# A change to a kernel

A Trainium2 kernel in raw Bass. Each change is traced through the code before it is run; then its result is given, and at the end why.

## The inputs

From the reference program:

~~~python
kernel_name = 'mk_recurrent_d1_jaxref_r8_dd72ae'
_drawn_inputs = setup_inputs
def setup_inputs(seed: int=0):
    np.random.seed(seed)
    _w = jnp.asarray
    def _L0_attn_setup():
        import jax, jax.numpy as jnp
        import numpy as np
        DIM = 512
        N_HEADS = 32
        HEAD_DIM = DIM // N_HEADS
        key = jax.random.key(seed)
        k0, k1, k2, k3, k4 = jax.random.split(key, 5)
        B, T = (2, 256)
        x = jax.random.normal(k0, (B, T, DIM), dtype=jnp.float32)
        s = 1.0 / np.sqrt(DIM)
        wq = jax.random.normal(k1, (DIM, DIM), dtype=jnp.float32) * s
        wk = jax.random.normal(k2, (DIM, HEAD_DIM), dtype=jnp.float32) * s
        wv = jax.random.normal(k3, (DIM, HEAD_DIM), dtype=jnp.float32) * s
        wo = jax.random.normal(k4, (DIM, DIM), dtype=jnp.float32) * s
        return {'x': x, 'wq': wq, 'wk': wk, 'wv': wv, 'wo': wo}
    _L0_attn_in = _L0_attn_setup()
    def _L0_ffn_setup():
        import jax, jax.numpy as jnp
        import numpy as np
        DIM = 512
        HID = 1376
        R = 16
        SCALING = 32.0 / 16.0
        def _lora_linear(x, w, a, b):
            base = jnp.einsum('bsd,od->bso', x, w)
            low = jnp.einsum('bsr,or->bso', jnp.einsum('bsd,rd->bsr', x, a), b)
            return base + low * SCALING
        key = jax.random.key(seed)
        ks = jax.random.split(key, 10)
        s_in = 1.0 / np.sqrt(DIM)
        s_hid = 1.0 / np.sqrt(HID)
        return {'x': jax.random.normal(ks[0], (4, 256, DIM), jnp.float32), 'w1': jax.random.normal(ks[1], (HID, DIM), jnp.float32) * s_in, 'w3': jax.random.normal(ks[2], (HID, DIM), jnp.float32) * s_in, 'w2': jax.random.normal(ks[3], (DIM, HID), jnp.float32) * s_hid, 'lora_A1': jax.random.normal(ks[4], (R, DIM), jnp.float32) * s_in, 'lora_B1': jax.random.normal(ks[5], (HID, R), jnp.float32) * 0.02, 'lora_A3': jax.random.normal(ks[6], (R, DIM), jnp.float32) * s_in, 'lora_B3': jax.random.normal(ks[7], (HID, R), jnp.float32) * 0.02, 'lora_A2': jax.random.normal(ks[8], (R, HID), jnp.float32) * s_hid, 'lora_B2': jax.random.normal(ks[9], (DIM, R), jnp.float32) * 0.02}
    _L0_ffn_in = _L0_ffn_setup()
    _d = {'L0_attn_x': _L0_attn_in['x'], 'L0_attn_wq': _L0_attn_in['wq'], 'L0_attn_wk': _L0_attn_in['wk'], 'L0_attn_wv': _L0_attn_in['wv'], 'L0_attn_wo': _L0_attn_in['wo'], 'L0_ffn_w1': _L0_ffn_in['w1'], 'L0_ffn_w3': _L0_ffn_in['w3'], 'L0_ffn_w2': _L0_ffn_in['w2'], 'L0_ffn_lora_A1': _L0_ffn_in['lora_A1'], 'L0_ffn_lora_B1': _L0_ffn_in['lora_B1'], 'L0_ffn_lora_A3': _L0_ffn_in['lora_A3'], 'L0_ffn_lora_B3': _L0_ffn_in['lora_B3'], 'L0_ffn_lora_A2': _L0_ffn_in['lora_A2'], 'L0_ffn_lora_B2': _L0_ffn_in['lora_B2']}
    _x0 = _d['L0_attn_x']
    _d['L0_attn_x'] = jax.random.normal(jax.random.fold_in(jax.random.key(seed), 1), (4, 256, 512), dtype=_x0.dtype)
    del _x0
    return _d
def setup_inputs(seed=0):
    import zlib
    import numpy as np
    out = dict(_drawn_inputs(seed))
    spreads = {}
    factors = {'L0_ffn_lora_A1': 4.384,
     'L0_ffn_lora_B1': 4.384,
     'L0_ffn_lora_A3': 3.008,
     'L0_ffn_lora_B3': 3.193,
     'L0_ffn_lora_A2': 3.146,
     'L0_ffn_lora_B2': 3.193}
    for name, (base, spread) in spreads.items():
        noise = np.random.default_rng([zlib.crc32(name.encode()), seed]).standard_normal(out[name].shape)
        drawn = base * np.exp(spread * noise) if base else spread * noise
        out[name] = jnp.asarray(drawn.astype(out[name].dtype))
    for name, factor in factors.items():
        out[name] = (out[name] * factor).astype(out[name].dtype)
    return out
~~~

## The kernel

This version passes the check below. Parts that the changes do not touch are left out, as marked.

~~~python
from contextlib import ExitStack
import numpy as np
import concourse.bass as bass
from concourse import mybir
F32 = mybir.dt.float32
F32R = mybir.dt.float32r
ALU = mybir.AluOpType
ACT = mybir.ActivationFunctionType
AX = mybir.AxisListType
P = 128
BATCH, SEQ, DIM = 4, 256, 512
TOK = BATCH * SEQ
HALF = TOK // 2
HID, RANK = 1376, 16
HEADS, HDIM = 32, 16
DT = DIM // P
HT = -(-HID // P)
HLAST = HID - (HT - 1) * P
LORA_SCALE = 2.0
LN_EPS = 1e-5
SCORE_SCALE = float(HDIM) ** -0.5
NEG = -1.0e30
UNITS = BATCH * HEADS // 8
RAW_RING = 4
AUX0, AUX_RING = 4, 4
KV_ROWS = 6 * HDIM + HDIM
Q_DMAS = 12
M_DMAS = 4
LROWS = 3 * RANK
UPPER = 64
LORA_TILES = [(0, 1), (1, 5), (5, HT)]
KROWS = 100
WARM_UP = 4
PER_SLOT = 10
def hid_rows(t):
    return P if t < HT - 1 else HLAST
def unit(u):
    return u // 8, (u % 8) // 2, u % 2
def plan():
    def hidden(n):
        t, i = n // 16, n % 16
        group = [("ffn1", t, i)]
        if t + 1 < HT:
            group += {3: [("ba", "w13", 2 * t + 2)], 7: [("ba", "w13", 2 * t + 3)]}.get(i, [])
            if t + 2 == HT and 8 <= i < 12:
                group.append(("w", "lora2", i - 8))
        else:
            group += {1: [("ba", "w2", 0)], 4: [("ba", "w2", 1)], 7: [("ba", "w2", 2)],
                      10: [("ba", "w2", 3)], 12: [("gsplit", 0, 0)], 14: [("gsplit", 0, 1)]}.get(i, [])
        return group
    def down(half):
        for k in range(HT):
            ahead = []
            if half == 0 and k + 4 < HT:
                ahead.append(("ba", "w2", k + 4))
            n = half * HT + k + 2
            if n < 2 * HT:
                ahead.append(("gsplit", n // HT, n % HT))
            if half == 0 and k >= HT - 4:
                ahead += [("w", "wo", k - HT + 4), ("osplit", 0, k - HT + 4)]
            if half == 1 and 1 <= k < 5:
                ahead.append(("osplit", 1, k - 1))
            if half == 1 and 4 <= k < 8:
                ahead.append(("wo", 1, k - 4))
            if half == 0 and k < 2:
                order = [(0, 0), (0, 1)] if k == 0 else [(1, 0), (1, 1), (0, 2), (0, 3), (1, 2), (1, 3)]
            elif half == 0 or k < HT - 4:
                order = [(k, d) for d in range(DT)]
            else:
                order = []
            yield ahead
            for kk, d in order:
                yield [("ffn2", half, kk, d)]
        if half == 1:
            for d in range(DT):
                yield [("ffn2", 1, k, d) for k in range(HT - 4, HT)] + [("fin", 1, d)]
    steps = [("stats", 0), ("ln", 0), ("w", "wkv", 0), ("lora", 0), ("xt", 0), ("xt", 1), ("xt", 2), ("xt", 3)]
    steps += [("xlo", i) for i in range(4)]
    steps += [("w", "wq", 0), ("kv", 0), ("stats", 1), ("ba", "w13", 0), ("ba", "w13", 1), ("klo", 0),
              ("q", 0), ("ln", 1)]
    for n in range(8):
        steps += hidden(n)
        steps += {0: [("xt", 4)], 1: [("xt", 5), ("xlo", 4)], 2: [("xt", 6), ("xlo", 5), ("lora", 1)],
                  3: [("xt", 7), ("xlo", 6)], 4: [("xlo", 7)], 6: [("lora", 2)]}.get(n, [])
    steps += [("kv", 1), ("klo", 1), ("vt", 0), ("vt", 1)]
    main = [hidden(n) for n in range(8, 16 * HT)] + [x for x in down(0) if x]
    at = 0
    for s in range(UNITS + 2):
        a, b, c = s, s - 1, s - 2
        for k in range(PER_SLOT):
            steps += main[at]
            at += 1
            if a < UNITS:
                steps += {0: [("max", a, 0)], 1: [("max", a, 1)], 2: [("max", a, 2)],
                          3: [("max", a, 3)], 4: [("max", a, 4)], 5: [("max", a, 5)],
                          8: [("mrow", a)]}.get(k, [])
            if 0 <= c < UNITS:
                steps += {1: [("pv", c)], 4: [("olt", c)], 8: [("ot", c)]}.get(k, [])
            if 0 <= b < UNITS:
                steps += {2: [("exp", b, 0)], 3: [("exp", b, 1)], 4: [("exp", b, 2)],
                          5: [("exp", b, 3)], 6: [("exp", b, 4)], 7: [("exp", b, 5)]}.get(k, [])
            if s % 2 == 0 and s // 2 + 1 < UNITS // 2:
                if k == 2 and s // 2 + 1 < 4:
                    steps.append(("w", "wq", s // 2 + 1))
                if k == 8:
                    steps.append(("q", s // 2 + 1))
    for group in main[at:]:
        steps += group
    steps += [("wo", 0, d) for d in range(DT)] + [("fin", 0, d) for d in range(DT)]
    for group in down(1):
        steps += group
    return steps
AUX_JOBS = {"xt", "kv", "vt", "ba", "q", "max", "mrow", "exp", "pv", "olt", "ot", "wo"}
def number(steps, kinds):
    return {s: n for n, s in enumerate(s for s in steps if s[0] in kinds)}
def mixed_block_kernel(nc, x, xT, wq, wkv, wo, w13T, w2T, A13, B13, lora2, consts, outT):
    steps = plan()
    aux_no = number(steps, AUX_JOBS)
    aux_steps = list(aux_no)
    split_no = number(steps, {"w", "ba"})
    merged_no = number(steps, {"ba"})
    fin_no = number(steps, {"fin"})
    raw_steps = [s for s in steps if s[0] in ("w", "ba", "fin")]
    raw_no = {s: n for n, s in enumerate(raw_steps)}
    with ExitStack() as ctx:
        def sb(name, shape, dt=F32):
            return ctx.enter_context(nc.sbuf_tensor(name, shape, dt))
        def sem(name):
            return ctx.enter_context(nc.semaphore(name))
        bank = [ctx.enter_context(nc.psum_tensor(f"bank{i}", [P, 512], F32)) for i in range(8)]
        ident = sb("ident", [P, P])
        mask_sel = sb("mask_sel", [P, 2 * P + 2])
        mask = mask_sel[:, 0:2 * P]
        sel = mask_sel[:, 2 * P:2 * P + 2]
        lora_b = sb("lora_b", [P, HT, 2, P], F32R)
        lora_a = sb("lora_a", [P, DIM], F32R)
        raw = sb("raw", [P, RAW_RING, 512])
        weff = sb("weff", [P, 2, 512])
        xsplit = sb("xsplit", [P, 2, DT, TOK], F32R)
        wq_s = sb("wq_s", [P, 4, 2, 512], F32R)
        w13 = sb("w13", [P, 2, 2, 2, 512], F32R)
        g = sb("g", [P, HT, TOK])
        u_t = sb("u_t", [P, 2, 512])
        qsplit = sb("qsplit", [P, 2, 2, 512], F32R)
        stack = [sb(f"stack{i}", [P, 4, 512], F32R) for i in range(2)]
        wkv_s = stack[1][:, 0:2, 0:DT * KV_ROWS].rearrange("p s (c m) -> p s c m", c=DT)
        kst = sb("kst", [P, 2, TOK], F32R)
        vext = sb("vext", [P, 8, 32])
        rowmax = sb("rowmax", [P, 2, 4, 2])
        mrow = sb("mrow", [16, SEQ])
        msplit = sb("msplit", [P, 2, 4, 4], F32R)
        p0 = sb("p0", [P, 2, 2, 2, SEQ])
        p1 = sb("p1", [P, 2, 4, P])
        ol = sb("ol", [P, 512])
        rden = sb("rden", [P, 2, 2, 4])
        on = sb("on", [P, 2, P])
        oT = sb("oT", [P, 4, TOK])
        stats = sb("stats", [P, 8, 6])
        mv = sb("mv", [P, 8, 2])
        lnv = sb("lnv", [P, 5, 8])
        warm = sb("warm", [P, 1])
        y = p0[:].rearrange("p a e b q -> p (a e b q)").rearrange("p (n t) -> p n t", n=4)
        const_in = sem("const_in")
        mask_in = sem("mask_in")
        k_rows_ready = sem("k_rows_ready")
        a13_in = sem("a13_in")
        b13_in = [sem(f"b13_in{i}") for i in range(len(LORA_TILES))]
        x_in = [sem(f"x_in{i}") for i in range(8)]
        raw_in = [sem(f"raw_in{i}") for i in range(RAW_RING)]
        q_moved = [sem(f"q_moved{i}") for i in range(2)]
        y_out = [sem(f"y_out{i}") for i in range(4)]
        aux_filled = sem("aux_filled")
        warm_ready = sem("warm_ready")
        lora_hi = sem("lora_hi")
# ... lines 175 to 178 left out
        xn_ready = sem("xn_ready")
        xhi_ready = sem("xhi_ready")
        xlo_ready = sem("xlo_ready")
        kv_copied = sem("kv_copied")
        k_hi = sem("k_hi")
# ... lines 184 to 188 left out
        w_hi = sem("w_hi")
        w_lo = sem("w_lo")
        h_ready = sem("h_ready")
        tanh_done = sem("tanh_done")
# ... lines 193 to 212 left out
        def x_tile(i):
            return g[:, 7 + i // 2, (i % 2) * 512:(i % 2) * 512 + 512]
        def xn_tile(i):
            return g[:, 3 + i // 2, (i % 2) * 512:(i % 2) * 512 + 512]
        kv_rows = g[0:KV_ROWS, 2, :]
        oT_flat = oT[:].rearrange("p o t -> p (o t)")
        b_raw = oT_flat[:, 0:HT * 2 * P].rearrange("p (t w m) -> p t w m", t=HT, w=2)
# ... lines 220 to 223 left out
        def wait_read(eng, step):
            kind, *at = step
            last_reader = {
                "xt": lambda i: (xlo_ready, i + 1),
                "kv": lambda half: (k_ready, half + 1),
                "vt": lambda half: (v_ready, half + 1),
                "ba": lambda name, i: (merged, merged_no[step] + 1),
                "q": lambda k: (q_lo, k + 1),
                "max": lambda u, k: (max_done, 6 * u + k + 1),
# ... lines 233 to 236 left out
                "ot": lambda u: (oT_ready, u + 1),
                "wo": lambda half, d: (s_read, DT * half + d + 1),
            }
            eng.wait_ge(*last_reader[kind](*at))
        def wait_filled(eng, step):
            eng.wait_ge(aux_filled, aux_no[step] + 1)
        def aux(step):
            return bank[AUX0 + aux_no[step] % AUX_RING]
        def split_dst(step, part):
            _, name, i = step
            if name == "wkv":
                return wkv_s[:, part]
            if name == "wq":
                return wq_s[:, i, part, :]
            if name == "wo":
                return stack[part][:, i, :]
            if name == "lora2":
                rows = slice(0, LROWS) if part == 0 else slice(2 * RANK, LROWS) if i < 3 else slice(0, RANK)
                return lora_b_flat[rows, i * 512:i * 512 + lora2_cols(i)]
            if name == "w2":
                if i < 4:
                    return wq_s[0:hid_rows(i), i, part, :]
                j = i - 4
                return xsplit[0:hid_rows(i), part, j // 2, (j % 2) * 512:(j % 2) * 512 + 512]
            t, h = i // 2, i % 2
            return w13[:, t % 2, :, part, 2 * h * P:2 * (h + 1) * P].rearrange("p w (c m) -> p c w m", c=2)
        def lora2_cols(i):
            return min(512, HID - i * 512) if i < 3 else DIM
        def split_src(step, part):
            kind, name, i = step
            if kind == "ba":
                tile = weff[:, merged_no[step] % 2, :]
            else:
                tile = raw[:, raw_no[step] % RAW_RING, :]
            if name == "wkv":
                return tile[:, 0:DT * KV_ROWS].rearrange("p (c m) -> p c m", c=DT)
            if name == "w13":
                return tile.rearrange("p (c w m) -> p c w m", c=2, w=2)
            if name == "w2":
                return tile[0:hid_rows(i)]
            if name == "lora2":
                rows = slice(0, LROWS) if part == 0 else slice(2 * RANK, LROWS) if i < 3 else slice(0, RANK)
                return tile[rows, 0:lora2_cols(i)]
            return tile
        def g_entry(half, k, part):
            n = (half * HT + k) % 4
            return w13[0:hid_rows(k), (n // 2 + 1) % 2, n % 2, part, :]
        def g_src(half, k):
            return g[0:hid_rows(k), k, half * HALF:(half + 1) * HALF]
        def s_tile(half, d):
            return g[:, d, half * HALF:(half + 1) * HALF]
        def o_hi_tile(o):
            return kst[:, o // 2, (o % 2) * 512:(o % 2) * 512 + 512]
        def o_lo_tile(o):
            return qsplit[:, o // 2, o % 2, :]
        block = ctx.enter_context(nc.Block())
        @block.sync
        def _(sp):
            def load_x(i):
                sp.dma_start(x_tile(i), x[i * P:(i + 1) * P, :]).then_inc(x_in[i], 16)
            def load_raw(step):
                n = raw_no[step]
                if n >= RAW_RING:
                    old = raw_steps[n - RAW_RING]
                    if old[0] == "w":
                        sp.wait_ge(w_lo, split_no[old] + 1)
                    elif old[0] == "ba":
                        sp.wait_ge(merged, merged_no[old] + 1)
                    else:
                        sp.wait_ge(y_ready, fin_no[old] + 1)
                kind, name, i = step
                tile = raw[:, n % RAW_RING, :]
                if kind == "fin":
                    half, d = name, i
                    src = xT[d * P:(d + 1) * P, half * HALF:(half + 1) * HALF]
                    dst = tile
                elif name == "wkv":
                    src, dst = wkv, tile[:, 0:DT * KV_ROWS]
                elif name == "wq":
                    src, dst = wq[i], tile
                elif name == "wo":
                    src, dst = wo[i * P:(i + 1) * P, :], tile
                elif name == "w2":
                    src, dst = w2T[i * P:i * P + hid_rows(i), :], tile[0:hid_rows(i)]
                elif name == "lora2":
                    cols = lora2_cols(i)
                    src, dst = lora2[:, i * 512:i * 512 + cols], tile[0:LROWS, 0:cols]
                else:
                    src, dst = w13T[i], tile
                sp.dma_start(dst, src).then_inc(raw_in[n % RAW_RING], 16)
            def move_queries(k):
                sp.wait_ge(q_lo, k + 1)
                if k >= 2:
                    wait_filled(sp, ("exp", 2 * (k - 2) + 1, 5))
                for blk, part in enumerate((0, 1, 0)):
                    for j in range(4):
                        sp.dma_start(stack[k % 2][32 * blk:32 * blk + 32, j, :].bitcast(F32),
                                     qsplit[32 * j:32 * j + 32, k % 2, part, :].bitcast(F32)
                                     ).then_inc(q_moved[k % 2], 16)
            def move_maxima(u):
                b2 = u % 2
                sp.wait_ge(mrow_ready, u + 1)
                for j in range(4):
                    sp.dma_start(stack[(u // 2) % 2][96:100, j, b2 * SEQ:(b2 + 1) * SEQ].bitcast(F32),
                                 mrow[4 * j:4 * j + 4, :]).then_inc(m_moved, 16)
            for i in range(4):
                load_x(i)
            sp.dma_start(ident[:], consts[:, 0:P]).then_inc(const_in, 16)
            def load_B13(part):
                t0, t1 = LORA_TILES[part]
                sp.dma_start(b_raw[:, t0:t1], B13[:, t0:t1]).then_inc(b13_in[part], 16)
            load_raw(raw_steps[0])
            load_B13(0)
            sp.dma_start(a_raw, A13).then_inc(a13_in, 16)
            load_raw(raw_steps[1])
            sp.dma_start(mask_sel[:], consts[:, P:3 * P + 2]).then_inc(mask_in, 16)
            load_raw(raw_steps[2])
            load_raw(raw_steps[3])
            for i in range(4, 8):
                load_x(i)
            load_B13(1)
            load_B13(2)
            for step in steps:
                if step in raw_no and raw_no[step] + RAW_RING < len(raw_steps):
                    load_raw(raw_steps[raw_no[step] + RAW_RING])
                if step[0] == "q":
                    move_queries(step[1])
                if step[0] == "mrow":
                    move_maxima(step[1])
                if step[0] == "fin":
                    _, half, d = step
                    sp.wait_ge(y_ready, fin_no[step] + 1)
                    sp.dma_start(outT[d * P:(d + 1) * P, half * HALF:(half + 1) * HALF],
                                 y[:, d, :]).then_inc(y_out[d], 16)
            for d in range(DT):
                sp.wait_ge(y_out[d], 32)
        @block.tensor
        def _(pe):
            def take_bank(step):
                n = aux_no[step]
                if n >= AUX_RING:
                    wait_read(pe, aux_steps[n - AUX_RING])
                return aux(step)
            def three_passes(out, w_parts, m_parts, start, stop):
                pe.matmul(out, w_parts[0], m_parts[0], start=start, stop=False)
                pe.matmul(out, w_parts[0], m_parts[1], start=False, stop=False)
                return pe.matmul(out, w_parts[1], m_parts[0], start=False, stop=stop)
            def x_parts(c, half):
                return [xsplit[:, part, c, half * HALF:(half + 1) * HALF] for part in (0, 1)]
            def xt(step):
                i = step[1]
                ps = take_bank(step)
                pe.wait_ge(xn_ready, i + 1)
                for c in range(DT):
                    mm = pe.transpose(ps[:, c * P:(c + 1) * P], xn_tile(i)[:, c * P:(c + 1) * P], ident[:])
                mm.then_inc(aux_filled, 1)
            def kv(step):
                half = step[1]
                ps = take_bank(step)
                pe.wait_ge(w_lo, split_no[("w", "wkv", 0)] + 1)
                pe.wait_ge(xlo_ready, 4 * (half + 1))
                for c in range(DT):
                    mm = three_passes(ps[0:KV_ROWS, :], [wkv_s[:, part, c, :] for part in (0, 1)],
                                      x_parts(c, half), c == 0, c == DT - 1)
                mm.then_inc(aux_filled, 1)
            def vt(step):
                half = step[1]
                ps = take_bank(step)
                pe.wait_ge(kv_copied, half + 1)
                for i in range(4):
                    t0 = half * HALF + i * P
                    mm = pe.transpose(ps[:, i * KV_ROWS:(i + 1) * KV_ROWS], kv_rows[:, t0:t0 + P],
                                      ident[0:KV_ROWS, 0:KV_ROWS])
                mm.then_inc(aux_filled, 1)
            def ba(step):
                _, name, i = step
                ps = take_bank(step)
                if name == "w2":
                    pe.wait_ge(w_lo, split_no[("w", "lora2", 3)] + 1)
                    m = hid_rows(i)
                    mm = pe.matmul(ps[0:m, :], a2[:, i * P:i * P + m], b2T, start=True, stop=True)
                else:
                    t, h = i // 2, i % 2
                    part = [t in range(*p) for p in LORA_TILES].index(True)
                    pe.wait_ge(lora_lo, 2 * part + 4)
                    rows = UPPER + LROWS
                    for c in range(2):
                        mm = pe.matmul(ps[:, c * 2 * P:(c + 1) * 2 * P],
                                       lora_a[0:rows, (2 * h + c) * P:(2 * h + c + 1) * P],
                                       lora_b[0:rows, t, :, :], start=True, stop=True)
                mm.then_inc(aux_filled, 1)
            def q(step):
                half, o, _ = unit(2 * step[1])
                ps = take_bank(step)
                pe.wait_ge(w_lo, split_no[("w", "wq", o)] + 1)
                for c in range(DT):
                    mm = three_passes(ps[:, :], [wq_s[:, o, part, c * P:(c + 1) * P] for part in (0, 1)],
                                      x_parts(c, half), c == 0, c == DT - 1)
                mm.then_inc(aux_filled, 1)
            def ffn1(step):
                _, t, i = step
                half, w, c = i // 8, (i // 4) % 2, i % 4
                m = hid_rows(t)
                if i == 0:
                    pe.wait_ge(w_lo, split_no[("ba", "w13", 2 * t)] + 1)
                if i == 2:
                    pe.wait_ge(w_lo, split_no[("ba", "w13", 2 * t + 1)] + 1)
                if t == 0 and i % 8 == 0:
                    pe.wait_ge(xlo_ready, 4 * (half + 1))
                if c == 0 and t >= 1:
                    pe.wait_ge(gate_done, 2 * (t - 1) + half + 1)
                ps = bank[2 * half + w]
                mm = three_passes(ps[0:m, :], [w13[:, t % 2, w, part, c * P:c * P + m] for part in (0, 1)],
                                  x_parts(c, half), c == 0, c == DT - 1)
                if c == DT - 1:
                    mm.then_inc(h_ready, 1)
            def causal_scores(step):
                _, u, k = step
                half, o, b2 = unit(u)
                kcol = (2 * half + b2) * SEQ
                st = stack[(u // 2) % 2]
                ps = take_bank(step)
                if k == 0:
                    pe.wait_ge(q_moved[(u // 2) % 2], 16 * Q_DMAS * (u // 4 + 1))
                    if u == 0:
                        pe.wait_ge(k_ready, 2)
                if k < 4:
                    mm = pe.matmul(ps[:, :], st[0:96, k, b2 * SEQ + P:b2 * SEQ + 2 * P],
                                   kst[0:96, :, kcol:kcol + SEQ], start=True, stop=True)
                else:
                    for n in range(2):
                        mm = pe.matmul(ps[:, 256 * n:256 * n + 256],
                                       st[0:96, 2 * (k - 4) + n, b2 * SEQ:b2 * SEQ + P],
                                       kst[0:96, :, kcol:kcol + P], start=True, stop=True)
                mm.then_inc(aux_filled, 1)
            def max_rows(step):
                u = step[1]
                ps = take_bank(step)
                pe.wait_ge(m_ready, u + 1)
                for qt in range(2):
                    mm = pe.transpose(ps[0:16, qt * P:(qt + 1) * P],
                                      msplit[:, qt].rearrange("p j r -> p (j r)").bitcast(F32), ident[:])
                mm.then_inc(aux_filled, 1)
            def shifted_scores(step):
                _, u, k = step
                half, o, b2 = unit(u)
                kcol = (2 * half + b2) * SEQ
                st = stack[(u // 2) % 2]
                ps = take_bank(step)
                if u == 0 and k == 0:
                    pe.wait_ge(k_rows_ready, 2)
                if k == 0:
                    pe.wait_ge(m_moved, 16 * M_DMAS * (u + 1))
                if k < 2:
                    mm = pe.matmul(ps[:, :], kst[0:KROWS, k, kcol + P:kcol + 2 * P],
                                   st[0:KROWS, :, b2 * SEQ + P:b2 * SEQ + 2 * P], start=True, stop=True)
                else:
                    pp, e = (k - 2) // 2, (k - 2) % 2
                    mm = pe.matmul(ps[:, :], kst[0:KROWS, e, kcol:kcol + P],
                                   st[0:KROWS, 2 * pp:2 * pp + 2, b2 * SEQ:(b2 + 1) * SEQ],
                                   start=True, stop=True)
                mm.then_inc(aux_filled, 1)
            def pv(step):
                u = step[1]
                half, o, b2 = unit(u)
                kt = 2 * (2 * half + b2)
                ps = take_bank(step)
                if u == 0:
                    pe.wait_ge(v_ready, 2)
                pe.wait_ge(p_masked, 3 * (u + 1))
                for j in range(4):
                    pe.matmul(ps[32 * j:32 * j + 32, :], vext[:, kt, :], p0[:, j // 2, :, j % 2, :],
                              start=True, stop=False)
                for j in range(4):
                    out = ps[32 * j:32 * j + 32, :].rearrange("p (e q) -> p e q", e=2)[:, :, P:2 * P]
                    mm = pe.matmul(out, vext[:, kt + 1, :], p1[:, :, j, :], start=False, stop=True)
                mm.then_inc(aux_filled, 1)
            def olt(step):
                u = step[1]
                ps = take_bank(step)
                pe.wait_ge(ol_ready, u + 1)
                for n in range(4):
                    mm = pe.transpose(ps[:, n * P:(n + 1) * P], ol[:, n * P:(n + 1) * P], ident[:])
                mm.then_inc(aux_filled, 1)
            def ot(step):
                u = step[1]
                ps = take_bank(step)
                pe.wait_ge(on_ready, u + 1)
                for qt in range(2):
                    mm = pe.transpose(ps[:, qt * P:(qt + 1) * P], on[:, qt, :], ident[:])
                mm.then_inc(aux_filled, 1)
            def ffn2(step):
                _, half, k, d = step
                m = hid_rows(k)
                if half == 0 and k == 0 and d % 2 == 0:
                    pe.wait_ge(gate_done, 2 * HT - 1 + d // 2)
                if d == 0:
                    pe.wait_ge(g_lo, half * HT + k + 1)
                    if half == 0:
                        pe.wait_ge(w_lo, split_no[("ba", "w2", k)] + 1)
                if k == 0 and half == 1:
                    pe.wait_ge(f_read, d + 1)
                w = [split_dst(("ba", "w2", k), part)[:, d * P:(d + 1) * P] for part in (0, 1)]
                mm = three_passes(bank[d][:, :], w, [g_entry(half, k, part) for part in (0, 1)],
                                  k == 0, k == HT - 1)
                if k == HT - 1:
                    mm.then_inc(f_ready, 1)
                elif d == DT - 1:
                    mm.then_inc(f_step, 1)
            def out_proj(step):
                _, half, d = step
                ps = take_bank(step)
                if d == 0:
                    pe.wait_ge(o_lo, 4 * (half + 1))
                    pe.wait_ge(w_lo, split_no[("w", "wo", 3)] + 1)
                for o in range(4):
                    mm = three_passes(ps[:, :], [stack[part][:, o, d * P:(d + 1) * P] for part in (0, 1)],
                                      [o_hi_tile(o), o_lo_tile(o)], o == 0, o == 3)
                mm.then_inc(aux_filled, 1)
# ... lines 556 to 558 left out
            pe.wait_ge(const_in, 16)
            do = {"xt": xt, "kv": kv, "vt": vt, "ba": ba, "q": q, "ffn1": ffn1, "max": causal_scores,
                  "mrow": max_rows, "exp": shifted_scores, "pv": pv, "olt": olt, "ot": ot,
                  "ffn2": ffn2, "wo": out_proj}
            for step in steps:
                if step[0] in do:
                    do[step[0]](step)
        @block.scalar
        def _(act):
            def split_weight(step):
                kind, name, i = step
                if kind == "ba":
                    act.wait_ge(merged, merged_no[step] + 1)
                else:
                    n = raw_no[step]
                    act.wait_ge(raw_in[n % RAW_RING], 16 * (n // RAW_RING + 1))
                if name == "w13" and i >= 4:
                    act.wait_ge(h_ready, 4 * (i // 2 - 1))
                if name == "lora2" and i == 0:
                    wait_filled(act, ("ba", "w13", 2 * HT - 1))
                if name == "w2" and i == 0:
                    wait_filled(act, ("q", UNITS // 2 - 1))
                if name == "w2" and i == 4:
                    act.wait_ge(h_ready, 4 * HT)
                if name == "wo" and i == 0:
                    wait_filled(act, ("exp", UNITS - 1, 5))
                nc.scalar.copy(split_dst(step, 0), split_src(step, 0)).then_inc(w_hi, 1)
            def split_lora(part):
                t0, t1 = LORA_TILES[part]
                if part == 0:
                    act.wait_ge(a13_in, 16)
                    nc.scalar.copy(lora_a[:], a_raw).then_inc(lora_hi, 1)
                act.wait_ge(b13_in[part], 16)
                nc.scalar.copy(lora_b[:, t0:t1], b_raw[:, t0:t1]).then_inc(lora_hi, 1)
            act.wait_ge(warm_ready, 1)
            nc.scalar.activation(warm[:], u_t[:, 0, 0:1], ACT.Sqrt)
            for step in steps:
                kind = step[0]
                if kind == "stats":
                    h = step[1]
                    act.wait_ge(var_ready, h + 1)
                    nc.scalar.activation(lnv[:, 4, 4 * h:4 * h + 4], lnv[:, 0, 4 * h:4 * h + 4],
                                         ACT.Sqrt).then_inc(std_ready, 1)
                elif kind == "lora":
                    split_lora(step[1])
                elif kind in ("w", "ba"):
                    split_weight(step)
                elif kind == "xt":
                    i = step[1]
                    wait_filled(act, step)
                    nc.scalar.copy(xsplit[:, 0, :, i * P:(i + 1) * P],
                                   aux(step)[:].rearrange("p (c t) -> p c t", c=DT)).then_inc(xhi_ready, 1)
                elif kind == "kv":
                    half = step[1]
                    wait_filled(act, step)
                    nc.scalar.copy(kv_rows[:, half * HALF:(half + 1) * HALF],
                                   aux(step)[0:KV_ROWS, :]).then_inc(kv_copied, 1)
                    if half == 0:
                        act.wait_ge(mask_in, 16)
# ... lines 618 to 641 left out
                elif kind == "exp":
                    _, u, k = step
                    wait_filled(act, step)
                    if k == 0 and u >= 1:
                        wait_filled(act, ("pv", u - 1))
                    if k < 2:
# ... lines 648 to 658 left out
                elif kind == "ot":
# ... lines 660 to 662 left out
                    nc.scalar.copy(oT[:, o, t0:t0 + SEQ], aux(step)[:, 0:SEQ]
                                   ).then_inc(oT_ready, 1)
                elif kind == "gsplit":
                    _, half, k = step
                    n = half * HT + k
# ... lines 668 to 672 left out
                    elif n - 4 == HT - 1:
                        act.wait_ge(f_ready, DT)
                    else:
                        act.wait_ge(f_step, n - 4)
                    nc.scalar.copy(g_entry(half, k, 0), g_src(half, k)).then_inc(g_hi, 1)
                elif kind == "osplit":
                    _, half, o = step
                    act.wait_ge(oT_ready, UNITS if half else UNITS // 2)
                    if o == 0:
                        if half == 0:
                            wait_filled(act, ("exp", UNITS - 1, 5))
                        else:
                            wait_filled(act, ("wo", 0, DT - 1))
                    nc.scalar.copy(o_hi_tile(o), oT[:, o, half * HALF:(half + 1) * HALF]).then_inc(o_hi, 1)
                elif kind == "wo":
                    wait_filled(act, step)
                    nc.scalar.activation(s_tile(*step[1:]), aux(step)[:], ACT.Copy, scale=0.5
                                         ).then_inc(s_read, 1)
                elif kind == "fin":
                    _, half, d = step
                    n = fin_no[step]
# ... lines 694 to 699 left out
        def _(dve):
            links = [0]
            def link(ins):
                links[0] += 1
                ins.then_inc(chain, 1)
                dve.wait_ge(chain, links[0])
            def statistics(h):
                for i in range(4 * h, 4 * h + 4):
                    dve.wait_ge(x_in[i], 16)
                    last = nc.vector.bn_stats(stats[:, i, :], x_tile(i))
                link(last)
                for i in range(4 * h, 4 * h + 4):
                    last = nc.vector.bn_aggr(mv[:, i, :], stats[:, i, :])
                link(last)
                cols = slice(4 * h, 4 * h + 4)
                nc.vector.tensor_scalar(lnv[:, 0, cols], mv[:, cols, 1], LN_EPS, None,
                                        ALU.add).then_inc(var_ready, 1)
# ... lines 717 to 732 left out
            link(nc.vector.memset(vext[:, :, HDIM:HDIM + 1], 1.0))
            for step in steps:
                kind = step[0]
                if kind == "stats":
                    statistics(step[1])
                elif kind == "ln":
                    layernorm(step[1])
                elif kind == "xlo":
                    i = step[1]
                    step = ("xt", i)
                    wait_filled(dve, step)
                    dve.wait_ge(xhi_ready, i + 1)
                    nc.vector.tensor_tensor(xsplit[:, 1, :, i * P:(i + 1) * P],
                                            aux(step)[:].rearrange("p (c t) -> p c t", c=DT),
                                            xsplit[:, 0, :, i * P:(i + 1) * P].bitcast(F32),
                                            ALU.subtract).then_inc(xlo_ready, 1)
                elif kind == "klo":
                    half = step[1]
                    if half == 0:
                        dve.wait_ge(mask_in, 16)
                    cols = slice(half * HALF, (half + 1) * HALF)
                    step = ("kv", half)
                    dve.wait_ge(k_hi, half + 1)
                    for e in range(2):
# ... lines 757 to 764 left out
                elif kind == "vt":
                    half = step[1]
                    wait_filled(dve, step)
                    nc.vector.tensor_copy(
                        vext[:, 4 * half:4 * half + 4, 0:HDIM],
                        aux(step)[:, 0:4 * KV_ROWS].rearrange("p (i r) -> p i r", i=4)[:, :, 96:KV_ROWS]
                    ).then_inc(v_ready, 1)
                elif kind == "ba":
                    _, name, i = step
                    n = raw_no[step]
# ... lines 775 to 777 left out
                    if m >= 2:
                        before = list(merged_no)[m - 2]
                        dve.wait_ge(w_lo, split_no[before] + 1)
                    whole = slice(0, hid_rows(i) if name == "w2" else P)
                    nc.vector.scalar_tensor_tensor(
                        out=weff[whole, m % 2, :], in0=aux(step)[whole, :], scalar=LORA_SCALE,
# ... lines 784 to 828 left out
                elif kind == "olt":
# ... lines 830 to 840 left out
                    last.then_inc(on_ready, 1)
                elif kind == "gsplit":
                    _, half, k = step
                    dve.wait_ge(g_hi, half * HT + k + 1)
                    nc.vector.tensor_tensor(g_entry(half, k, 1), g_src(half, k),
                                            g_entry(half, k, 0).bitcast(F32), ALU.subtract).then_inc(g_lo, 1)
                elif kind == "fin":
                    _, half, d = step
                    n = fin_no[step]
# ... lines 850 to 863 left out
        def _(pool):
            def lora_rows(part):
                t0, t1 = LORA_TILES[part]
                jobs = []
                for w, base in enumerate((0, UPPER)):
                    jobs.append((lora_b[base:base + RANK, t0:t1, w, :], b_raw[base:base + RANK, t0:t1, w, :]))
                    if part == 0:
                        rows = slice(base + 2 * RANK, base + LROWS)
                        jobs.append((lora_a[rows], a_raw[rows]))
                pool.wait_ge(lora_hi, part + 2)
                done = 0 if part == 0 else 2 * part + 2
                for n, (split, whole) in enumerate(jobs):
                    last = nc.gpsimd.tensor_tensor(split, whole, split.bitcast(F32), ALU.subtract)
                    last.then_inc(lora_lo, 1)
                    pool.wait_ge(lora_lo, done + n + 1)
            for step in steps:
                kind = step[0]
                if kind == "lora":
                    lora_rows(step[1])
                elif kind in ("w", "ba"):
                    pool.wait_ge(w_hi, split_no[step] + 1)
                    if step[1] == "lora2":
                        pool.wait_ge(w_lo, split_no[step])
                        pool.wait_ge(p_masked, sum(s[0] == "exp" and s[2] % 2 == 1
                                                   for s in steps[:steps.index(step)]))
                    lo = split_dst(step, 1)
                    nc.gpsimd.tensor_tensor(lo, split_src(step, 1), lo.bitcast(F32) if step[1] == "lora2"
                                            else split_dst(step, 0).bitcast(F32), ALU.subtract
                                            ).then_inc(w_lo, 1)
                    if step[1] == "lora2":
                        pool.wait_ge(w_lo, split_no[step] + 1)
                elif kind == "exp" and step[2] % 2 == 1:
                    _, u, k = step
                    pool.wait_ge(exp_done, 6 * u + k + 1)
# ... lines 898 to 910 left out
def kernel(L0_attn_x, L0_attn_wq, L0_attn_wk, L0_attn_wv, L0_attn_wo, L0_ffn_w1, L0_ffn_w3, L0_ffn_w2,
# ... lines 912 to 915 left out
    def padded(a, rows, cols):
        a = np.asarray(a)
        return np.pad(a, ((0, rows - a.shape[0]), (0, cols - a.shape[1])))
    w13 = np.stack([padded(np.asarray(w).T, DIM, HT * P) for w in (L0_ffn_w1, L0_ffn_w3)])
    w13 = w13.reshape(2, 2, 2, P, HT, P).transpose(4, 1, 3, 2, 0, 5).reshape(2 * HT, P, 4 * P)
    wq = np.asarray(L0_attn_wq).reshape(DT, P, 4, P).transpose(2, 1, 0, 3).reshape(4, P, DT * P)
    wkv = np.concatenate([np.asarray(L0_attn_wk)] * 6 + [np.asarray(L0_attn_wv)], axis=1)
    wkv = wkv.reshape(DT, P, KV_ROWS).transpose(1, 0, 2).reshape(P, DT * KV_ROWS)
    consts = np.zeros((P, 3 * P + 2), np.float32)
    consts[:, 0:P] = np.eye(P)
# ... lines 926 to 931 left out
    for w, (a, b) in enumerate(((L0_ffn_lora_A1, L0_ffn_lora_B1), (L0_ffn_lora_A3, L0_ffn_lora_B3))):
        rows = slice(w * UPPER, w * UPPER + LROWS)
        A13[rows] = np.concatenate([np.asarray(a)] * 3)
        B13[rows, :, w] = np.concatenate([padded(np.asarray(b).T, RANK, HT * P)] * 3).reshape(LROWS, HT, P)
    lora2 = np.concatenate([padded(L0_ffn_lora_A2, RANK, 3 * 512), np.asarray(L0_ffn_lora_B2).T], axis=1)
    arrays = {
        "x": x, "xT": x.T, "wq": wq, "wkv": wkv, "wo": L0_attn_wo, "w13T": w13, "w2T": np.asarray(L0_ffn_w2).T,
        "A13": A13, "B13": B13, "lora2": np.concatenate([lora2] * 3),
        "consts": consts,
    }
    arrays = {f"in_{k}": np.ascontiguousarray(v) for k, v in arrays.items()}
    nc = bacc.Bacc("TRN2", target_bir_lowering=False, num_devices=1)
    ap = {k[3:]: nc.dram_tensor(k, v.shape, F32, kind="ExternalInput").ap() for k, v in arrays.items()}
    outT = nc.dram_tensor("outT", (DIM, TOK), F32, kind="ExternalOutput").ap()
    mixed_block_kernel(nc, ap["x"], ap["xT"], ap["wq"], ap["wkv"], ap["wo"], ap["w13T"], ap["w2T"], ap["A13"],
                       ap["B13"], ap["lora2"], ap["consts"], outT)
    r = run_bass_kernel_spmd(nc, [arrays], core_ids=[0])
    return np.ascontiguousarray(r.results[0]["outT"].T).reshape(BATCH, SEQ, DIM)
~~~

## The check

Each version is built for the chip and then run in the instruction-level simulator with its race detector on. The run must end, and the outputs must be finite and agree with the reference within bounds. A version can fail by a data race, a semaphore race, a deadlock, NaN or inf, wrong values, a read of memory that it has not written, or a refusal by the build. The simulator fills memory that was never written with NaN and refuses most reads of bytes that still belong to an earlier tile.

## Change 1, to the kernel above

~~~diff
--- before.py
+++ after.py
@@ -42,11 +42,12 @@
         group = [("ffn1", t, i)]
         if t + 1 < HT:
             group += {3: [("ba", "w13", 2 * t + 2)], 7: [("ba", "w13", 2 * t + 3)]}.get(i, [])
-            if t + 2 == HT and 8 <= i < 12:
-                group.append(("w", "lora2", i - 8))
+            if t + 2 == HT:
+                group += {9: [("w", "lora2", 3)], 13: [("w", "lora2", 0)]}.get(i, [])
         else:
-            group += {1: [("ba", "w2", 0)], 4: [("ba", "w2", 1)], 7: [("ba", "w2", 2)],
-                      10: [("ba", "w2", 3)], 12: [("gsplit", 0, 0)], 14: [("gsplit", 0, 1)]}.get(i, [])
+            group += {1: [("ba", "w2", 0)], 2: [("w", "lora2", 1)], 4: [("ba", "w2", 1)], 6: [("ba", "w2", 2)],
+                      8: [("w", "lora2", 2)], 10: [("ba", "w2", 3)], 12: [("gsplit", 0, 0)],
+                      14: [("gsplit", 0, 1)]}.get(i, [])
         return group
     def down(half):
         for k in range(HT):
@@ -76,12 +77,12 @@
                 yield [("ffn2", 1, k, d) for k in range(HT - 4, HT)] + [("fin", 1, d)]
     steps = [("stats", 0), ("ln", 0), ("w", "wkv", 0), ("lora", 0), ("xt", 0), ("xt", 1), ("xt", 2), ("xt", 3)]
     steps += [("xlo", i) for i in range(4)]
-    steps += [("w", "wq", 0), ("kv", 0), ("stats", 1), ("ba", "w13", 0), ("ba", "w13", 1), ("klo", 0),
-              ("q", 0), ("ln", 1)]
+    steps += [("w", "wq", 0), ("ba", "w13", 0), ("ba", "w13", 1), ("kv", 0), ("stats", 1), ("ln", 1),
+              ("q", 0)]
     for n in range(8):
         steps += hidden(n)
-        steps += {0: [("xt", 4)], 1: [("xt", 5), ("xlo", 4)], 2: [("xt", 6), ("xlo", 5), ("lora", 1)],
-                  3: [("xt", 7), ("xlo", 6)], 4: [("xlo", 7)], 6: [("lora", 2)]}.get(n, [])
+        steps += {2: [("xt", 4), ("xt", 5), ("xlo", 4), ("xlo", 5)], 3: [("lora", 1)],
+                  4: [("xt", 6), ("xt", 7), ("xlo", 6), ("xlo", 7), ("klo", 0)], 6: [("lora", 2)]}.get(n, [])
     steps += [("kv", 1), ("klo", 1), ("vt", 0), ("vt", 1)]
     main = [hidden(n) for n in range(8, 16 * HT)] + [x for x in down(0) if x]
     at = 0
@@ -106,7 +107,8 @@
                     steps.append(("q", s // 2 + 1))
     for group in main[at:]:
         steps += group
-    steps += [("wo", 0, d) for d in range(DT)] + [("fin", 0, d) for d in range(DT)]
+    for d in range(DT):
+        steps += [("wo", 0, d), ("fin", 0, d)]
     for group in down(1):
         steps += group
     return steps
@@ -393,11 +395,14 @@
             def kv(step):
                 half = step[1]
                 ps = take_bank(step)
+                pe.wait_ge(xhi_ready, 4 * (half + 1))
                 pe.wait_ge(w_lo, split_no[("w", "wkv", 0)] + 1)
-                pe.wait_ge(xlo_ready, 4 * (half + 1))
-                for c in range(DT):
-                    mm = three_passes(ps[0:KV_ROWS, :], [wkv_s[:, part, c, :] for part in (0, 1)],
-                                      x_parts(c, half), c == 0, c == DT - 1)
+                for w_part, m_part in ((0, 0), (1, 0), (0, 1)):
+                    if m_part == 1:
+                        pe.wait_ge(xlo_ready, 4 * (half + 1))
+                    for c in range(DT):
+                        mm = pe.matmul(ps[0:KV_ROWS, :], wkv_s[:, w_part, c, :], x_parts(c, half)[m_part],
+                                       start=(w_part, m_part, c) == (0, 0, 0), stop=(m_part, c) == (1, DT - 1))
                 mm.then_inc(aux_filled, 1)
             def vt(step):
                 half = step[1]
@@ -413,6 +418,7 @@
                 ps = take_bank(step)
                 if name == "w2":
                     pe.wait_ge(w_lo, split_no[("w", "lora2", 3)] + 1)
+                    pe.wait_ge(w_lo, split_no[("w", "lora2", i // 4)] + 1)
                     m = hid_rows(i)
                     mm = pe.matmul(ps[0:m, :], a2[:, i * P:i * P + m], b2T, start=True, stop=True)
                 else:
~~~

### Trace

1. The diff, hunk by hunk.
 - `hidden`: the `("w", "lora2", i)` steps change order to 3, 0 (t = 9), then 1, 2 (t = 10). `("ba", "w2", 2)` moves from i = 7 to i = 6. This touches `raw`, `lora_b_flat`, `w_hi`, `w_lo`.
 - Start of `steps`: `ba w13 0/1` go ahead of `kv 0`. `klo 0` leaves the prologue and `ln 1` precedes `q 0`.
 - Dictionary over n = 0..7: `xt 4..7`, `xlo 4..7`, `klo 0` and `lora 1` get new places. This touches the aux bank ring (banks 4..7), `lora_hi`, `lora_lo`, `k_ready`.
 - Tail: `wo 0 d` and `fin 0 d` alternate.
 - `kv`: twelve matmuls in pass order, with the `xhi_ready` wait first and the `xlo_ready` wait before the last pass.
 - `ba` for `w2`: one more `w_lo` wait, on lora2 tile `i // 4`.

2. lora2 order. Does lora2 3, now the first tile, overwrite `lora_b` while the last `ba w13` matmul reads it? The guard `if name == "lora2" and i == 0: wait_filled(act, ("ba", "w13", 2 * HT - 1))` now comes one lora2 step late. However, `ba w13 21` is at t = 9, i = 7 and lora2 3 is at i = 9. ACT's `split_weight` of `ba w13 21` has by then passed `act.wait_ge(merged, merged_no[step] + 1)`, the count that belongs to the merge of that bank. The merge line's own waits are partly left out, but its input is that aux bank. The wait on `merged` is the printed order for the write.

3. Readers of lora2. `ba w2 i` reads columns i*128 up to at most i*128 + 127 of A2. A tile is 512 columns, so the tile is i // 4: w2 0..3 use tile 0, 4..7 tile 1, 8..10 tile 2. The added `pe.wait_ge(w_lo, split_no[("w", "lora2", i // 4)] + 1)` names that tile, and the retained wait names tile 3. `split_no` is built from the new step order and the waits are on counts, so the order 3, 0, 1, 2 is carried along. Tile 1 is stepped at i = 2 of t = 10 and tile 2 at i = 8, both before `ba w2 4` in `down(0)`. This place closes.

4. `kv` pass order. Twelve matmuls go into one bank: start is true only for (0, 0, c = 0), and stop only for (0, 1, c = 3). Products hi·hi, lo·hi and hi·lo are the same three as `three_passes` had. The high parts are guarded by `xhi_ready >= 4`, the low parts by `xlo_ready >= 4`, and `w_lo` covers both weight parts. The bank comes from `take_bank`. The Trainium skill's PSUM page says that a first matmul clears the bits and later ones accumulate, which fits a single open group in this bank.

5. Prologue. Aux numbers now run: xt 0..3 = 0..3, ba w13 0 = 4, ba w13 1 = 5, kv 0 = 6, q 0 = 7. `ba w13 0` needs `lora_lo >= 2*0 + 4 = 4`. Part 0 of `lora_rows` has two `lora_b` jobs and two `lora_a` jobs, so it gives 4, and `lora 0` precedes it in `steps`. `kv 0` takes bank 4 + 2, last used by xt 2, which frees on `xlo_ready >= 3`; those steps also come earlier.

6. Dictionary hunk, n by n. `hidden(n)` is appended before the extras for n.
 - n = 0, 1: only `ffn1 (0,0)` and `(0,1)`.
 - n = 2: `ffn1`, then xt 4 (aux 8), xt 5 (aux 9), xlo 4, xlo 5.
 - n = 3: `hidden(3)` gives `ffn1 (0,3)` and `ba w13 2` (aux 10), followed by `lora 1`.
 - n = 4: `ffn1`, xt 6, xt 7, xlo 6, xlo 7, klo 0.
 Earlier, `lora 1` was at the end of n = 2, one place ahead of `ba w13 2`.

7. Which part does `ba w13 2` need? In `ba`, t = 2 // 2 = 1 and `LORA_TILES` is (0, 1), (1, 5), (5, 11), so part = 1. PE executes `pe.wait_ge(lora_lo, 2 * part + 4)`, which is `lora_lo >= 6`. Part 0 yields 4. The other two come only from `lora_rows(1)` on Pool, in the `lora 1` step.

8. Can Pool reach `lora 1`? Pool walks `steps` in order. At `ba w13 2` it executes `pool.wait_ge(w_hi, split_no[step] + 1)`, before `lora 1`. `w_hi` rises only with ACT's copy in `split_weight`. For that step ACT first executes `act.wait_ge(merged, merged_no[step] + 1)`, with `merged_no` = 2, hence `merged >= 3`. That count belongs to the DVE merge of the bank PE has not yet filled, as PE stands at `lora_lo >= 6`.

9. Does ACT offer another way out? ACT's `split_lora(1)` is likewise in the later `lora 1` step, and Pool's `pool.wait_ge(lora_hi, part + 2)` needs 3 from it. ACT is blocked at `merged >= 3`. The circle is PE on `lora_lo`, Pool on `w_hi`, ACT on `merged`, DVE on PE's matmul. DVE's own wait before the merge is among the left-out lines; yet its operand `aux(step)` is the bank PE would fill, and that merge cannot be correct ahead of it. No semaphore timing changes this: the cycle is in program order.

10. The bank ring gives a second look at the same step. Aux 10 needs aux 6 = kv 0 released: `wait_read` maps `"kv"` to `k_ready >= half + 1`, so `k_ready >= 1`. The `klo 0` step that subtracts from that bank now lies at the end of n = 4, after DVE's `ba w13 2`. The increment of `k_ready` is in left-out lines, but it fits in `klo`. That would be a further cycle through PE and DVE at the same instruction.

11. Earlier traffic, briefly: xt 4 (aux 8) and xt 5 (aux 9) need the merges of ba 0 and ba 1, both stepped before. SP's `load_raw` waits lag by four raw steps. `move_queries(0)` needs only `q_lo >= 1`, from q 0. Nothing printed before `ba w13 2` shows a race or NaN.

12. Tail: `wo 0 d` followed by `fin 0 d` keeps each sum tile's writer before its use. SP's load at `fin 0 0` waits on `y_ready` for `fin 0 0` itself, not on a later step. Lines of `fin` on ACT and DVE are left out, and execution does not get this far.

13. Weighing: the lora2 reordering and the `kv` passes hold by printed waits. The move of `lora 1` behind `ba w13 2` stops PE, ACT, DVE and Pool on every schedule, early in the run, with the `kv 0` bank likely adding another cycle. The forecast is a deadlock.

Verdict before the run: it deadlocks (chance of passing: 2 in 100).

### Result

The version deadlocked.

~~~text
DeadlockException: Deadlock detected!
simulate(): machine quiescent with 20 timeline(s) still parked — deadlock:
  core 0 I-2600: parked on SemWait { wait: SyncWait { sync_type: semaphore, id: 139, ant_name: Some("merged"), wait_mode: sem_ge_imm, wait_value: Some(3), wait_reg: None }, receive_overhead_ns: 8 }
  core 0 I-3328: parked on SemWait { wait: SyncWait { sync_type: semaphore, id: 125, ant_name: Some("aux_filled"), wait_mode: sem_ge_imm, wait_value: Some(11), wait_reg: None }, receive_overhead_ns: 11 }
  core 0 I-4258: parked on SemWait { wait: SyncWait { sync_type: semaphore, id: 142, ant_name: Some("w_hi"), wait_mode: sem_ge_imm, wait_value: Some(5), wait_reg: None }, receive_overhead_ns: 35 }
[cut]
~~~

## Trying a fix

Steps 8 and 10 found it: `merged` 3 is ACT's wait, `aux_filled` 11 DVE's, `w_hi` 5 Pool's, all for `ba w13 2`; PE's line is cut. The `lora 1` and `klo 0` moves set it off. Both must precede `hidden(3)`; n = 2's end suffices.

~~~diff
--- before.py
+++ after.py
@@ -82,6 +82,6 @@
     for n in range(8):
         steps += hidden(n)
-        steps += {2: [("xt", 4), ("xt", 5), ("xlo", 4), ("xlo", 5)], 3: [("lora", 1)],
-                  4: [("xt", 6), ("xt", 7), ("xlo", 6), ("xlo", 7), ("klo", 0)], 6: [("lora", 2)]}.get(n, [])
+        steps += {2: [("xt", 4), ("xt", 5), ("xlo", 4), ("xlo", 5), ("klo", 0), ("lora", 1)],
+                  4: [("xt", 6), ("xt", 7), ("xlo", 6), ("xlo", 7)], 6: [("lora", 2)]}.get(n, [])
     steps += [("kv", 1), ("klo", 1), ("vt", 0), ("vt", 1)]
     main = [hidden(n) for n in range(8, 16 * HT)] + [x for x in down(0) if x]
~~~

With both steps at the end of n = 2, `k_ready` can reach 1 and `lora_lo` 6 before any engine waits on `ba w13 2`. Aux numbers stay the same; 11 to 16 reuse banks whose readers are stepped earlier. The remaining risk is a second fault hidden by the early stop, in the late `lora2` order or in the alternating `wo` and `fin` steps, whose bodies are partly left out. The printed waits cover both, so a pass is likely. Chance of passing: 85 in 100.

The patched version passed the check.

The run confirms that both cycles are gone and that nothing else fails in the simulator; the patched version was not run on a chip. The patch cures the fault, giving up only the later places of `lora 1` and `klo 0`. "Both must precede `hidden(3)`" is too strict: preceding `ba w13 2` suffices, so the gap between `("ffn1", 0, 3)` and `ba w13 2` is another place, untested. The forecast's `wo` and `fin` coverage partly guesses at left-out lines.

## Why change 1 failed

The deciding rule is the code's: each engine walks `steps` in order, so a job hangs when an engine that makes its operand or frees its bank must first pass a wait that depends on that job, directly or through another engine. In the first kernel `lora 1` at n = 2 came ahead of `ba w13 2`, which was aux 11 on the bank of `q 0`; `klo 0` in the prologue came ahead of `xt 4` (aux 8), which was then the job on the bank of `kv 0`. The change made `ba w13 2` aux 10, on the bank of `kv 0`. A chip would hang too (not run): the Trainium skill's hang page names unsatisfiable semaphore waits as a cause.

The trace in hindsight. The forecast was right. The message and the printed code bear out that Pool cannot reach `lora 1`, as in steps 7 to 9; the cycle of step 10 is inferred, since it rests on `klo 0` raising `k_ready`. Step 8, "as PE stands at `lora_lo >= 6`", and step 9's "PE on `lora_lo`" are likely false: `ps = take_bank(step)` runs first, so by code order PE likely halts at `k_ready >= 1`; the increment of `k_ready` is in left-out lines. Step 6, "one place ahead of `ba w13 2`", is false: `("ffn1", 0, 3)` lies between, so two places. Step 13's "likely adding another cycle" ranks second what PE meets first. Step 9 rested on left-out DVE waits; the message confirms DVE at `aux_filled` 11. The patched version's pass covers the lora2 order, the `kv` passes and the tail together, in the simulator.

To carry over. When steps are reordered in a list that every engine walks, renumber the ring jobs and check that no engine that must release a job's bank or make its operands waits on that job first, testing `take_bank` before the later waits; stepping those producers earlier in the list is the plain way.
